# A change to a kernel

A Trainium2 kernel in raw Bass. Each change is traced through the code before it is run; then its result is given, and at the end why.

## The inputs

From the reference program:

~~~python
kernel_name = 'mk_gnn_resnorm_d1_gnn_r32_a27dbc'
_drawn_inputs = setup_inputs
def setup_inputs(seed: int=0):
    np.random.seed(seed)
    _w = jnp.asarray
    def _rec_inputs():
        import jax
        import jax.numpy as jnp
        _gk = jax.random.key(seed)
        x = -0.000202 + 1 * jax.random.normal(jax.random.fold_in(_gk, 1), (25000, 256), jnp.float32)
        src = jax.random.randint(jax.random.fold_in(_gk, 2), (12500,), 0, 25000, jnp.int32)
        dst = jax.random.randint(jax.random.fold_in(_gk, 3), (12500,), 0, 25000, jnp.int32)
        _o = jnp.argsort(dst, stable=True)
        src = src[_o]
        dst = dst[_o]
        edge_attr_256 = -5.16925e-05 + 1.00005 * jax.random.normal(jax.random.fold_in(_gk, 11), (12500, 256), jnp.float32)
        return (x, src, dst, edge_attr_256)
    x, src, dst, edge_attr_256 = _rec_inputs()
    def _L0_gnn_setup():
        import jax, jax.numpy as jnp
        import numpy as np
        N, E, F = (25000, 12500, 256)
        EPS = 1e-05
        def _bn(h, gamma, beta):
            mu = jnp.mean(h, axis=0)
            var = jnp.var(h, axis=0)
            return (h - mu) * jax.lax.rsqrt(var + EPS) * gamma + beta
        key = jax.random.key(seed)
        ks = jax.random.split(key, 8)
        def w(k, shape):
            return jax.random.normal(k, shape, jnp.float32) * 0.05
        return {'x': jax.random.normal(ks[0], (N, F), jnp.float32), 'edge_index': jax.random.randint(ks[1], (2, E), 0, N, dtype=jnp.int32), 'edge_attr': jax.random.normal(ks[2], (E, F), jnp.float32), 'w_full1': w(ks[3], (F, 3 * F)), 'b_full1': jnp.zeros((F,), jnp.float32), 'w_full2': w(ks[4], (F, F)), 'b_full2': jnp.zeros((F,), jnp.float32), 'w_n1': w(ks[5], (F, 3 * F)), 'b_n1': jnp.zeros((F,), jnp.float32), 'w_n2': w(ks[6], (F, F)), 'b_n2': jnp.zeros((F,), jnp.float32), 'gamma_int': jnp.ones((F,), jnp.float32), 'beta_int': jnp.zeros((F,), jnp.float32), 'gamma_bn': jnp.ones((F,), jnp.float32), 'beta_bn': jnp.zeros((F,), jnp.float32)}
    _L0_gnn_all = _L0_gnn_setup()
    _L0_gnn_in = {k: v for k, v in _L0_gnn_all.items() if k in ('w_full1', 'b_full1', 'w_full2', 'b_full2', 'w_n1', 'b_n1', 'w_n2', 'b_n2', 'gamma_int', 'beta_int', 'gamma_bn', 'beta_bn')}
    del _L0_gnn_all
    return {'x': x, 'src': src, 'dst': dst, 'edge_attr_256': edge_attr_256, 'L0_gnn_w_full1': _L0_gnn_in['w_full1'], 'L0_gnn_b_full1': _L0_gnn_in['b_full1'], 'L0_gnn_w_full2': _L0_gnn_in['w_full2'], 'L0_gnn_b_full2': _L0_gnn_in['b_full2'], 'L0_gnn_w_n1': _L0_gnn_in['w_n1'], 'L0_gnn_b_n1': _L0_gnn_in['b_n1'], 'L0_gnn_w_n2': _L0_gnn_in['w_n2'], 'L0_gnn_b_n2': _L0_gnn_in['b_n2'], 'L0_gnn_gamma_int': _L0_gnn_in['gamma_int'], 'L0_gnn_beta_int': _L0_gnn_in['beta_int'], 'L0_gnn_gamma_bn': _L0_gnn_in['gamma_bn'], 'L0_gnn_beta_bn': _L0_gnn_in['beta_bn']}
def setup_inputs(seed=0):
    import zlib
    import numpy as np
    out = dict(_drawn_inputs(seed))
    spreads = {'L0_gnn_b_full1': (0.0, 0.8),
     'L0_gnn_b_full2': (0.0, 0.8),
     'L0_gnn_b_n1': (0.0, 0.295),
     'L0_gnn_b_n2': (0.0, 0.1),
     'L0_gnn_gamma_int': (1.0, 0.6),
     'L0_gnn_beta_int': (0.0, 0.8),
     'L0_gnn_gamma_bn': (1.0, 0.2),
     'L0_gnn_beta_bn': (0.0, 0.1)}
    factors = {}
    for name, (base, spread) in spreads.items():
        noise = np.random.default_rng([zlib.crc32(name.encode()), seed]).standard_normal(out[name].shape)
        drawn = base * np.exp(spread * noise) if base else spread * noise
        out[name] = jnp.asarray(drawn.astype(out[name].dtype))
    for name, factor in factors.items():
        out[name] = (out[name] * factor).astype(out[name].dtype)
    return out
~~~

## The kernel

This version passes the check below. Parts that the changes do not touch are left out, as marked.

~~~python
from contextlib import ExitStack
import concourse.bass as bass
from concourse import mybir
F32 = mybir.dt.float32
F32R = mybir.dt.float32r
I32 = mybir.dt.int32
ALU = mybir.AluOpType
ACT = mybir.ActivationFunctionType
P = 128
EPS = 1e-5
def in_order(eng, body, pieces, ring):
    for first, count in pieces:
        looped = count // ring * ring if count >= 2 * ring else 0
        if looped:
            with eng.Fori(0, looped // ring) as i:
                for u in range(ring):
                    s = first + u
                    body(i * ring + s, s % ring, i + s // ring)
        for s in range(first + looped, first + count):
            body(s, s % ring, s // ring)
def gnn_program(nc, x, src, dst, edge_attr, w_full1, b_full1, w_full2, b_full2,
                w_n1, b_n1, w_n2, b_n2, gamma_int, beta_int, gamma_bn, beta_bn, out):
    N, F = x.shape
# ... lines 24 to 26 left out
    TG = 4
    GE = TG * P
    G = E // GE
# ... lines 30 to 34 left out
    TR = (N + DUMP + 1023) // 1024 * 1024
    ZR = TR // (G + 1) // P
    assert ZR * P * (G + 1) == TR
    RJ = 5
    NJ = N // P
    C = NJ // RJ
    assert C * RJ == NJ
    NTAIL = N - NJ * P
    NMAIN = NJ * P
    RES = 24
    HM = MC * GE + TG * F
    hm_dram = nc.dram_tensor("hm_dram", (G + 1, P, HM), F32, kind="Internal").ap()
    table = nc.dram_tensor("node_table", (TR, F), F32, kind="Internal").ap()
# ... lines 48 to 53 left out
    def sem(name):
        return ctx.enter_context(nc.semaphore(name))
    def rows_of(g):
        return [P] * TG if not (isinstance(g, int) and g == G) else TAIL
    with ctx:
        def keep(name, shape, dt=F32):
            return ctx.enter_context(nc.sbuf_tensor(name, shape, dt))
        bank = ctx.enter_context(nc.psum_tensor("bank", [P, 8, 512], F32))
        ident = keep("ident", [P, P])
        ones = keep("ones", [P, P])
# ... lines 64 to 69 stand in the diff
        passed = {n: sem("passed_" + n) for n in ("sp", "act", "dve", "pool")}
        def pass_waits(eng, n):
            eng.sem_inc(passed[n], 1)
        def bn_coefficients(dve, mean, var, gamma, beta, scale, shift, step, var_done, std_done):
            n = [0]
            def link(ins):
                n[0] += 1
                ins.then_inc(step, 1)
                dve.wait_ge(step, n[0])
            dve.tensor_scalar(var, var, 0.0, EPS, ALU.max, ALU.add).then_inc(var_done, 1)
            dve.wait_ge(std_done, 1)
            link(dve.reciprocal(var, var))
            link(dve.tensor_tensor(scale, var, gamma, ALU.mult))
            link(dve.tensor_tensor(mean, mean, scale, ALU.mult))
            link(dve.tensor_tensor(shift, beta, mean, ALU.subtract))
        def bn_std(act, var, var_done, std_done):
            act.wait_ge(var_done, 1)
            act.activation(var, var, ACT.Sqrt).then_inc(std_done, 1)
        with ExitStack() as s1:
            def sb(name, shape, dt=F32):
                return s1.enter_context(nc.sbuf_tensor(name, shape, dt))
# ... lines 91 to 106 left out
            before = sb("before", [P, GE])
# ... lines 108 to 116 left out
            c_ident, c_ones, c_mask = sem("c_ident"), sem("c_ones"), sem("c_mask")
            c_zero, c_idx = sem("c_zero"), sem("c_idx")
            idx_in, w_in, vec_in = sem("idx_in"), sem("w_in"), sem("vec_in")
            idx_float, idx_turned, idx_ready = sem("idx_float"), sem("idx_turned"), sem("idx_ready")
            w_turned, w_hi, w_lo = sem("w_turned"), sem("w_hi"), sem("w_lo")
            cur_ready = sem("cur_ready")
            land_x = [sem("land_x0"), sem("land_x1")]
            land_e = [sem("land_e0"), sem("land_e1")]
            drow_in = [sem("drow_in0"), sem("drow_in1")]
            turned, hi_ready, lo_ready = sem("turned"), sem("hi_ready"), sem("lo_ready")
# ... lines 127 to 144 left out
            def _(sp):
# ... lines 146 to 151 left out
                def load_rows(g, slot):
                    rows = rows_of(g)
# ... lines 154 to 169 left out
                for to, v in ((b2c, b2[H]), (gamma_c, gamma_int), (beta_c, beta_int)):
                    sp.dma_start(to[:, :], v.rearrange("(c m) -> m c", m=P), allow_slow_non_contiguous=True).then_inc(vec_in, 16)
                for to, v in ((b2b, b2[M]), (gamma_row, gamma_bn), (beta_row, beta_bn)):
                    sp.dma_start(to[:, :], v.rearrange("(o f) -> o f", o=1).to_broadcast([P, F])).then_inc(vec_in, 16)
                load_rows(1, 1)
                sp.wait_ge(c_zero, 1)
                def store(g, slot):
                    sp.wait_ge(taken[H], g * 2 + 2)
                    pass_waits(sp, "sp")
                    sp.wait_ge(taken[M], g * 2 + 2)
                    pass_waits(sp, "sp")
                    sp.dma_start(hm_dram[bass.ds(g, 1), :, :].rearrange("o p n -> (o p) n"),
                                 hm[:, slot, :]).then_inc(stored[slot], 16)
                def body(g, slot, turn):
                    sp.dma_start(table[bass.ds(g * (P * ZR), P * ZR), :].rearrange("(p j) f -> p j f", p=P),
                                 zero[:, :].unsqueeze(1).to_broadcast([P, ZR, F])).then_inc(zeroed, 16)
                    if not (isinstance(g, int) and g == 0):
                        store(g - 1, 1 - slot)
                    if not (isinstance(g, int) and g + 2 > G):
                        sp.wait_ge(turned, KC * g + KC)
                        pass_waits(sp, "sp")
                        sp.wait_ge(counted, g + 1)
                        pass_waits(sp, "sp")
                        load_rows(g + 2, slot)
# ... lines 194 to 205 left out
            def _(pool):
                pool.memset(idx_raw[:, :, :], 0).then_inc(c_idx, 1)
                pool.memset(ident[:, :], 0.0).then_inc(c_ident, 1)
                pool.wait_ge(c_ident, 1)
                pool.affine_select(out=ident[:, :], in_=ident[:, :], compare_op=ALU.not_equal, fill=1.0, base=0,
# ... lines 211 to 216 stand in the diff
                    pool.wait_ge(cur_ready, g + 1)
                    pass_waits(pool, "pool")
                    for kind in range(2):
                        for t, r in enumerate(rows_of(g)):
                            pool.indirect_dma_start(
# ... lines 222 to 231 left out
                pool.iota(lane[:, :, :], pattern=[[0, G + 1], [P, TG]], base=N, channel_multiplier=1).then_inc(lane_made, 1)
                def body(g, slot, turn):
                    if not (isinstance(g, int) and g + 2 > G):
                        pool.wait_ge(turned, KC * g + KC)
                        gather(g + 2, slot)
                in_order(pool, body, [(0, 1), (1, G - 4), (G - 3, 2)], 2)
            @block.scalar
            def _(act):
                for u, (layer, b, k) in enumerate(units):
                    act.wait_ge(w_turned, u + 1)
                    to = (w1hl if layer == 1 else w2hl)[0][:, b, k, :]
                    act.activation(to, bank[:, TURN + u % 2, 0:F], ACT.Copy).then_inc(w_hi, 1)
                act.wait_ge(vec_in, 16 * 8)
                def round_chunk(g, k):
# ... lines 246 to 249 left out
                    act.activation(xT[0][:, k, 0:n], bank[:, TURN + k % 2, 0:n], ACT.Copy).then_inc(hi_ready, 1)
# ... lines 251 to 270 left out
                def body(g, slot, turn):
                    silu(g, H)
                    if not (isinstance(g, int) and g == G):
                        for k in range(KC):
                            round_chunk(g + 1, k)
                    silu(g, M)
                    take_h(g, slot, turn)
# ... lines 278 to 282 left out
            def _(dve):
# ... lines 284 to 312 left out
                def take_m(g, slot):
                    rows = rows_of(g)
# ... lines 315 to 335 left out
                def count_earlier(g, slot, turn):
                    rows = rows_of(g)
# ... lines 338 to 349 left out
                def body(g, slot, turn):
                    split(g, H)
                    if not (isinstance(g, int) and g == 0):
                        take_m(g - 1, 1 - slot)
                        count_h(g - 1, 1 - slot)
                    if not (isinstance(g, int) and g == G):
                        for k in range(KC):
                            rest_chunk(g + 1, k)
                    split(g, M)
                    count_earlier(g, slot, turn)
# ... lines 360 to 386 left out
            def _(pe):
# ... lines 388 to 400 left out
                def turn_chunk(g, k, slot, turn):
                    rows = rows_of(g)
# ... lines 403 to 409 left out
                    kind, half = divmod(k, F // P)
# ... lines 411 to 441 left out
                def layer2_m(g):
                    rows = rows_of(g)
# ... lines 444 to 456 left out
                def body(g, slot, turn):
                    for k in range(KC):
                        layer1(g, H, k)
                    if not (isinstance(g, int) and g == 0):
                        layer2_m(g - 1)
                    for k in range(KC):
                        layer1(g, M, k)
                        if not (isinstance(g, int) and g == G):
                            turn_chunk(g + 1, k, 1 - slot, turn + slot)
                    layer2_h(g)
# ... lines 467 to 471 left out
        with ExitStack() as s2:
            def sb(name, shape, dt=F32):
                return s2.enter_context(nc.sbuf_tensor(name, shape, dt))
# ... lines 475 to 478 left out
            msg = sb("msg", [P, 2, TG, F])
            msg_hl = [sb("msg_hi", [P, 2, TG, F], F32R), sb("msg_lo", [P, 2, TG, F], F32R)]
# ... lines 481 to 483 left out
            group_in = [sem(f"group_in{i}") for i in range(R2)]
            scored, score_turned, msg_ready = sem("scored"), sem("score_turned"), sem("msg_ready")
            msg_hi_ready, msg_lo_ready, same_ready = sem("msg_hi_ready"), sem("msg_lo_ready"), sem("same_ready")
            combined, sums_ready, added = sem("combined"), sem("sums_ready"), sem("added")
            cur2_ready = sem("cur2_ready")
            same_at = [sum(range(b + 1)) * P for b in range(TG)]
            block = s2.enter_context(nc.Block())
            def is_first(g, n=1):
                return isinstance(g, int) and g < n
            def parts_of(g):
                rows = rows_of(g)
                return [(P, slice(0, TG))] if len(rows) == TG else [(r, slice(t, t + 1)) for t, r in enumerate(rows)]
            def edge_banks(first, par):
                return bank[:, first + 2 * par:first + 2 * par + 2, :].rearrange("p b (t f) -> p (b t) f", t=2)
            @block.sync
            def _(sp):
                def load(g, slot):
                    rows = rows_of(g)
# ... lines 502 to 513 left out
                                     .to_broadcast([P, REST])).then_inc(group_in[slot], 16)
                for g in range(R2):
                    load(g, g)
                def body(g, slot, turn):
                    sp.wait_ge(same_ready, g + 1)
# ... lines 519 to 525 stand in the diff
                    par = slot % 2
                    if not is_first(g, 2):
                        dve.wait_ge(msg_lo_ready, g - 1)
                    dve.wait_ge(score_turned, g + 1)
# ... lines 530 to 536 stand in the diff
                    if not is_first(g, 2):
                        dve.wait_ge(combined, g - 1)
                    for b, r in enumerate(rows):
                        n = min((b + 1) * P, GE if len(rows) == TG else REST)
# ... lines 541 to 543 left out
                def low(g, slot):
                    par = slot % 2
# ... lines 546 to 550 left out
                def body(g, slot, turn):
                    low(g, slot)
                    if not (isinstance(g, int) and g == G):
                        message(g + 1, (slot + 1) % R2, turn + (slot + 1) // R2)
                        compare(g + 1, (slot + 1) % R2)
# ... lines 556 to 559 left out
            def _(act):
                def score_of(g, slot, turn):
                    rows = rows_of(g)
                    n = GE if len(rows) == TG else REST
                    act.wait_ge(group_in[slot], turn * 32 + (32 if len(rows) == TG else 64))
# ... lines 565 to 570 left out
                def high(g, slot):
                    par = slot % 2
                    act.wait_ge(msg_ready, g + 1)
                    if not is_first(g, 2):
                        act.wait_ge(combined, g - 1)
                    for r, ts in parts_of(g):
                        last = act.activation(msg_hl[0][0:r, par, ts, :], msg[0:r, par, ts, :], ACT.Copy)
                    last.then_inc(msg_hi_ready, 1)
                def take_sums(g, slot):
                    par = slot % 2
                    act.wait_ge(combined, g + 1)
                    if not is_first(g, 2):
                        act.wait_ge(added, 64 * g - 64)
                    for r, ts in parts_of(g):
# ... lines 585 to 594 stand in the diff
                high(0, 0)
                in_order(act, body, [(0, 2), (2, G - 4), (G - 2, 3)], R2)
            @block.tensor
            def _(pe):
# ... lines 599 to 609 stand in the diff
                    rows, par = rows_of(g), slot % 2
                    pe.wait_ge(same_ready, g + 1)
                    pe.wait_ge(msg_lo_ready, g + 1)
                    if not is_first(g, 2):
                        pe.wait_ge(sums_ready, g - 1)
                    for a, ra in enumerate(rows):
                        for b in range(a, len(rows)):
                            for v in range(2):
                                last = pe.matmul(edge_banks(0, par)[0:ra, a, :],
# ... lines 619 to 643 stand in the diff
                            in_=sums[0:r, slot, t, :], in_offset=None, compute_op=ALU.add).then_inc(added, 16)
                in_order(pool, body, [(0, 1), (1, G - 2), (G - 1, 2)], 2)
                pool.wait_ge(added, 64 * G + 16 * len(TAIL))
        with ExitStack() as s3:
            def sb(name, shape, dt=F32):
                return s3.enter_context(nc.sbuf_tensor(name, shape, dt))
            R = 3
            RT = 2 * R
            W = RJ * F
# ... lines 653 to 655 left out
            xr = sb("xr", [P, R, W])
            ob = sb("ob", [P, R, W])
            unread = sb("unread", [P, W], mybir.dt.bfloat16)
            tail_t = sb("tail_t", [P, F])
            tail_x = sb("tail_x", [P, F])
            tail_o = sb("tail_o", [P, F])
            row_sum = sb("row_sum", [P, RT, RJ])
            row_sq = sb("row_sq", [P, RT, RJ])
            row_mean = sb("row_mean", [P, RT, RJ])
            row_var = sb("row_var", [P, RT, RJ])
            row_rstd = sb("row_rstd", [P, RT, RJ])
            row_shift = sb("row_shift", [P, RT, RJ])
            table_v = table[0:NMAIN, :].rearrange("(p c j) f -> p c (j f)", p=P, c=C)
# ... lines 669 to 675 stand in the diff
                return v[:, bass.ds(c, 1), :].rearrange("p o n -> p (o n)")
            ahead = (RES - 1 - 3) // RT * RT
            PIECES = [(0, 3), (3, ahead), (3 + ahead, RES - 1 - ahead),
                      (RES + 2, (C - 1 - RES - 2) // RT * RT)]
            PIECES.append((sum(PIECES[-1]), C - sum(PIECES[-1])))
            stays = {}
            def chunks_in_order(eng, body):
                for first, count in PIECES:
                    stays["now"] = first < RES
                    in_order(eng, body, [(first, count)], RT)
            def in_res(c):
                return c < RES if isinstance(c, int) else stays["now"]
            def kept(c, slot, part=slice(0, W)):
                if in_res(c):
                    return res[:, bass.ds(c, 1), part].rearrange("p o n -> p (o n)")
# ... lines 691 to 777 stand in the diff
            tail_ready, tail_stored, tail_step, tail_std = sem("tail_ready"), sem("tail_stored"), sem("tail_step"), sem("tail_std")
# ... lines 779 to 784 stand in the diff
                def body(c, slot, turn):
                    if not is_first(c, R):
                        sp.wait_ge(y_ready, c - R + 1)
                        pass_waits(sp, "sp")
                    sp.dma_start(xr[:, slot % R, :], chunk(x_v, c)).then_inc(x_in[slot % R], 16)
# ... lines 790 to 798 stand in the diff
                sp.wait_ge(tail_ready, 1)
                sp.dma_start(out[NMAIN:N, :], tail_o[0:NTAIL, :]).then_inc(tail_stored, 16)
                sp.wait_ge(tail_stored, 16)
                for i in range(R):
                    sp.wait_ge(out_done[i], 16 * ((C - i + R - 1) // R))
            @block.tensor
            def _(pe):
                sums_pe(pe)
                pe.wait_ge(shift_ready, 1)
# ... lines 808 to 821 stand in the diff
                def scale(c, slot, turn):
                    if not in_res(c):
# ... lines 824 to 873 stand in the diff
                    s[0] += 1
# ... lines 875 to 880 stand in the diff
                link(dve.tensor_tensor(tt, tt, n_shift[0:n, :], ALU.add))
                link(dve.tensor_tensor(tt, tt, tail_x[0:n, :], ALU.add))
                link(dve.scalar_tensor_tensor(out=tt, in0=tt, scalar=0.0, in1=tail_x[0:n, :],
                                              op0=ALU.max, op1=ALU.add, accum_out=total))
                link(dve.scalar_tensor_tensor(out=tail_o[0:n, :], in0=tt, scalar=1.0, in1=tt,
                                              op0=ALU.mult, op1=ALU.mult, accum_out=squares))
                link(dve.tensor_scalar(mean, total, 1.0 / F, None, ALU.mult))
                link(dve.tensor_tensor(var, mean, mean, ALU.mult))
                link(dve.scalar_tensor_tensor(out=var, in0=squares, scalar=1.0 / F, in1=var, op0=ALU.mult, op1=ALU.subtract))
                dve.tensor_scalar(var, var, 0.0, EPS, ALU.max, ALU.add).then_inc(tail_var, 1)
# ... lines 891 to 893 left out
                dve.tensor_scalar(tail_o[0:n, :], tt, rstd, None, ALU.mult).then_inc(tail_ready, 1)
            @block.scalar
            def _(act):
                sums_act(act)
                def squares(c, slot):
                    act.wait_ge(y_ready, c + 1)
                    if not is_first(c, 1):
                        act.wait_ge(y_squared, c)
                    pass_waits(act, "act")
                    for j in range(RJ):
                        last = act.activation(unread[:, row(j)], kept(c, slot, row(j)), ACT.Square,
                                              accum_out=row_sq[:, slot, j:j + 1])
                    last.then_inc(y_squared, 1)
                def root(c, slot):
                    act.wait_ge(var_ready, c + 1)
                    act.activation(row_var[:, slot, :], row_var[:, slot, :], ACT.Sqrt).then_inc(std_ready, 1)
                def norm(c, slot, turn):
                    act.wait_ge(coef, c + 1)
# ... lines 912 to 923 stand in the diff
                    squares(c, slot)
                    if not is_first(c, 3):
                        put(c - 3, (slot + RT - 3) % RT)
                    if not is_first(c, 1):
                        root(c - 1, (slot + RT - 1) % RT)
                    if not is_first(c, 2):
                        norm(c - 2, (slot + RT - 2) % RT, turn - (1 if slot < 2 else 0))
# ... lines 931 to 958 left out
~~~

## The check

Each version is built for the chip and then run in the instruction-level simulator with its race detector on. The run must end, and the outputs must be finite and agree with the reference within bounds. A version can fail by a data race, a semaphore race, a deadlock, NaN or inf, wrong values, a read of memory that it has not written, or a refusal by the build. The simulator fills memory that was never written with NaN and refuses most reads of bytes that still belong to an earlier tile. The race detector takes semaphore waits and drains, with what follows from them, as order. Queue order serves between TensorE's matmuls and transposes, except in the row-tile case below; on another engine it does not order a compute instruction's write after an earlier compute instruction's read, whatever the distance. It also counts as data races, when nothing orders them, two engines on one PSUM bank and 32-partition quadrant, reads included; two matmuls from different row tiles of one tiling mode into one bank and quadrant; and two Pool instructions in which different Q7 cores both read or both write the same 16 partitions, the cores being counted from each operand's start partition. A wait on an engine's compute instruction covers its earlier compute instructions. Most reads of SBUF or PSUM bytes last written under another tensor's name are refused, padding included.

## Change 1, to the kernel above

~~~diff
--- before.py
+++ after.py
@@ -64,6 +64,7 @@
         dst_col = keep("dst_col", [P, (G + 1) * TG])
         scatter_idx = keep("scatter_idx", [P, (G + 1) * TG], I32)
         earlier = keep("earlier", [P, (G + 1) * TG])
+        ones_r = keep("ones_r", [P, P], F32R)
         h_scale, h_shift = keep("h_scale", [P, MC]), keep("h_shift", [P, MC])
         n_scale, n_shift = keep("n_scale", [P, F]), keep("n_shift", [P, F])
         gamma_row, beta_row = keep("gamma_row", [P, F]), keep("beta_row", [P, F])
@@ -211,6 +212,7 @@
                                    pattern=[[-1, P]], channel_multiplier=1).then_inc(c_ident, 1)
                 pool.memset(zero[:, :], 0.0).then_inc(c_zero, 1)
                 pool.memset(ones[:, :], 1.0).then_inc(c_ones, 1)
+                pool.memset(ones_r[:, :].bitcast(F32), 1.0).then_inc(c_ones, 1)
                 def gather(g, slot):
                     n = len(rows_of(g))
                     pool.tensor_copy(cur[:, slot, :, 0:n], idx[:, :, bass.ds(g * TG, n)]).then_inc(cur_ready, 1)
@@ -519,7 +521,7 @@
                     pass_waits(sp, "sp")
                     load(g + R2, slot)
                 in_order(sp, body, [(0, G - R2), (G - R2, 1)], R2)
-            SC = 4
+            SC, CS = 4, 6
             @block.vector
             def _(dve):
                 def message(g, slot, turn):
@@ -530,7 +532,7 @@
                     for r, ts in parts_of(g):
                         k = TG if r == P and ts.stop == TG else 1
                         m = hm2[0:r, slot, MC * GE:HM].rearrange("p (t f) -> p t f", f=F)[:, ts, :]
-                        last = dve.tensor_tensor(msg[0:r, par, ts, :], edge_banks(SC, par)[0:r, ts, :], m, ALU.mult)
+                        last = dve.tensor_tensor(msg[0:r, par, ts, :], edge_banks(SC, 0)[0:r, ts, :], m, ALU.mult)
                     last.then_inc(msg_ready, 1)
                 def compare(g, slot):
                     rows = rows_of(g)
@@ -585,10 +587,10 @@
                         last = act.activation(sums[0:r, par, ts, :], edge_banks(0, par)[0:r, ts, :], ACT.Copy)
                     last.then_inc(sums_ready, 1)
                 def body(g, slot, turn):
+                    if not (isinstance(g, int) and g + 1 > G):
+                        high(g + 1, slot + 1)
                     if not (isinstance(g, int) and g + 2 > G):
                         score_of(g + 2, (slot + 2) % R2, turn + (slot + 2) // R2)
-                    if not (isinstance(g, int) and g + 1 > G):
-                        high(g + 1, slot + 1)
                     take_sums(g, slot)
                 score_of(0, 0, 0)
                 score_of(1, 1, 0)
@@ -599,11 +601,11 @@
                 def turn_scores(g, slot):
                     par = slot % 2
                     pe.wait_ge(scored, g + 1)
-                    if not is_first(g, 2):
-                        pe.wait_ge(msg_ready, g - 1)
+                    if not is_first(g, 1):
+                        pe.wait_ge(msg_ready, g)
                     for c in range(MC):
                         for t, r in enumerate(rows_of(g)):
-                            last = pe.transpose(edge_banks(SC, par)[0:r, t, c * P:(c + 1) * P],
+                            last = pe.transpose(edge_banks(SC, 0)[0:r, t, c * P:(c + 1) * P],
                                                 score[:, par, c, t * P:t * P + r], ident[:, :])
                     last.then_inc(score_turned, 1)
                 def combine(g, slot):
@@ -619,25 +621,30 @@
                                                  same[0:rows[b], par, same_at[b] + a * P:same_at[b] + a * P + ra],
                                                  msg_hl[v][0:rows[b], par, b, :],
                                                  start=(b == a and v == 0), stop=(b == len(rows) - 1 and v == 1))
+                    for b, r in enumerate(rows):
+                        for v in range(2):
+                            last = pe.matmul(bank[:, CS, 0:F], ones_r[0:r, :], msg_hl[v][0:r, par, b, :],
+                                             start=(is_first(g, 1) and b == 0 and v == 0),
+                                             stop=(isinstance(g, int) and g == G and b == len(rows) - 1 and v == 1))
                     last.then_inc(combined, 1)
                 def body(g, slot, turn):
+                    if not (isinstance(g, int) and g + 1 > G):
+                        turn_scores(g + 1, 1 - slot)
                     combine(g, slot)
-                    if not (isinstance(g, int) and g + 2 > G):
-                        turn_scores(g + 2, slot)
                 turn_scores(0, 0)
-                turn_scores(1, 1)
                 in_order(pe, body, [(0, 2), (2, G - 4), (G - 2, 3)], 2)
             @block.gpsimd
             def _(pool):
                 def body(g, slot, turn):
                     rows = rows_of(g)
-                    if not is_first(g, 1):
-                        pool.wait_ge(added, 64 * g)
                     pool.tensor_copy(cur2[:, slot, 0:len(rows)], scatter_idx[:, bass.ds(g * TG, len(rows))]).then_inc(cur2_ready, 1)
                     pool.wait_ge(cur2_ready, g + 1)
                     pass_waits(pool, "pool")
                     pool.wait_ge(sums_ready, g + 1)
                     pass_waits(pool, "pool")
+                    if not is_first(g, 1):
+                        pool.wait_ge(added, 64 * g)
+                        pass_waits(pool, "pool")
                     for t, r in enumerate(rows):
                         pool.indirect_dma_start(
                             out=table, out_offset=bass.IndirectOffsetOnAxis(ap=cur2[0:r, slot, t:t + 1], axis=0),
@@ -669,7 +676,6 @@
             x_v = x[0:NMAIN, :].rearrange("(p c j) f -> p c (j f)", p=P, c=C)
             out_v = out[0:NMAIN, :].rearrange("(p c j) f -> p c (j f)", p=P, c=C)
             acc2 = sb("acc2", [P, W])
-            ones_r = sb("ones_r", [64, P], F32R)
             shift_hl = sb("shift_hl", [64, 2 * F], F32R)
             n_mean, n_var = sb("n_mean", [P, F]), sb("n_var", [P, F])
             def chunk(v, c):
@@ -691,87 +697,75 @@
                 return tr[:, slot % RT, part]
             def row(j):
                 return slice(j * F, (j + 1) * F)
-            if True:
-                t_in = [sem(f"t_in{i}") for i in range(RT)]
-                tail_in, sq_ready, sq_summed = sem("tail_in"), sem("sq_ready"), sem("sq_summed")
-                col_summed, tail_sq, sq_zero = sem("col_summed"), sem("tail_sq"), sem("sq_zero")
-                n_step, shift_ready = sem("n_step"), sem("shift_ready")
-                cols_ready, bn2, bn2_var, bn2_std = sem("cols_ready"), sem("bn2"), sem("bn2_var"), sem("bn2_std")
-                def sums_sp(sp):
-                    sp.dma_start(tail_t[0:NTAIL, :], table[NMAIN:N, :]).then_inc(tail_in, 16)
-                    sp.dma_start(tail_x[0:NTAIL, :], x[NMAIN:N, :]).then_inc(tail_in, 16)
-                    def body(c, slot, turn):
-                        if not is_first(c, RT):
-                            sp.wait_ge(sq_ready, c - RT + 1)
-                            sp.wait_ge(col_summed, c - RT + 1)
-                            pass_waits(sp, "sp")
-                        sp.dma_start(kept(c, slot), chunk(table_v, c)).then_inc(t_in[slot], 16)
-                    stays["now"] = True
-                    in_order(sp, body, [(0, RT), (RT, RES - RT)], RT)
-                    stays["now"] = False
-                    in_order(sp, body, [(RES, C - RES)], RT)
-                def sums_act(act):
-                    def body(c, slot, turn):
-                        act.wait_ge(t_in[slot], turn * 16 + 16)
-                        if not is_first(c, R):
-                            act.wait_ge(sq_summed, c - R + 1)
-                        pass_waits(act, "act")
-                        act.activation(ob[:, slot % R, :], kept(c, slot), ACT.Square).then_inc(sq_ready, 1)
-                    chunks_in_order(act, body)
-                    act.wait_ge(tail_in, 32)
-                    act.activation(tail_o[0:NTAIL, :], tail_t[0:NTAIL, :], ACT.Square).then_inc(tail_sq, 1)
-                    bn_std(act, n_var[:, :], bn2_var, bn2_std)
-                def sums_dve(dve):
-                    dve.memset(ones_r[:, :].bitcast(F32), 1.0)
-                    dve.memset(shift_hl[:, :].bitcast(F32), 0.0)
-                    dve.memset(acc2[:, :], 0.0).then_inc(sq_zero, 1)
-                    dve.wait_ge(sq_zero, 1)
-                    def body(c, slot, turn):
-                        dve.wait_ge(sq_ready, c + 1)
-                        if not is_first(c, 1):
-                            dve.wait_ge(sq_summed, c)
-                        dve.tensor_tensor(acc2[:, :], acc2[:, :], ob[:, slot % R, :], ALU.add).then_inc(sq_summed, 1)
-                    chunks_in_order(dve, body)
-                    dve.wait_ge(cols_ready, 1)
-                    dve.tensor_scalar(n_mean[:, :], bank[:, 0, 0:F], 1.0 / N, None, ALU.mult).then_inc(n_step, 1)
-                    dve.wait_ge(n_step, 1)
-                    dve.tensor_tensor(n_var[:, :], n_mean[:, :], n_mean[:, :], ALU.mult).then_inc(n_step, 1)
-                    dve.wait_ge(n_step, 2)
-                    dve.scalar_tensor_tensor(out=n_var[:, :], in0=bank[:, 1, 0:F], scalar=1.0 / N, in1=n_var[:, :],
-                                             op0=ALU.mult, op1=ALU.subtract).then_inc(n_step, 1)
-                    dve.wait_ge(n_step, 3)
-                    bn_coefficients(dve, n_mean[:, :], n_var[:, :], gamma_row[:, :], beta_row[:, :],
-                                    n_scale[:, :], n_shift[:, :], bn2, bn2_var, bn2_std)
-                    for half in range(2):
-                        to = slice(half * F, (half + 1) * F)
-                        for r in (0, 32):
-                            last = dve.tensor_copy(shift_hl[r:r + 1, to], n_shift[r:r + 1, :])
-                    last.then_inc(n_step, 1)
-                    dve.wait_ge(n_step, 4)
-                    for half in range(2):
-                        to = slice(half * F, (half + 1) * F)
-                        last = dve.tensor_tensor(shift_hl[32:33, to], n_shift[32:33, :],
-                                                 shift_hl[32:33, to].bitcast(F32), ALU.subtract)
-                    last.then_inc(shift_ready, 1)
-                def sums_pe(pe):
-                    def body(c, slot, turn):
-                        pe.wait_ge(t_in[slot], turn * 16 + 16)
-                        for j in range(RJ):
-                            last = pe.matmul(bank[:, 0, 0:F], ones[:, :], kept(c, slot, row(j)),
-                                             start=(is_first(c, 1) and j == 0), stop=False)
-                        last.then_inc(col_summed, 1)
-                    chunks_in_order(pe, body)
-                    pe.wait_ge(tail_in, 32)
-                    pe.matmul(bank[:, 0, 0:F], ones[0:NTAIL, :], tail_t[0:NTAIL, :], start=False, stop=True)
-                    pe.wait_ge(tail_sq, 1)
-                    pe.matmul(bank[:, 1, 0:F], ones[0:NTAIL, :], tail_o[0:NTAIL, :], start=True, stop=False)
-                    pe.wait_ge(sq_summed, C)
-                    for j in range(RJ):
-                        last = pe.matmul(bank[:, 1, 0:F], ones[:, :], acc2[:, row(j)], start=False, stop=(j == RJ - 1))
-                    last.then_inc(cols_ready, 1)
+            t_in = [sem(f"t_in{i}") for i in range(RT)]
+            tail_in, sq_ready, sq_summed = sem("tail_in"), sem("sq_ready"), sem("sq_summed")
+            tail_sq, sq_zero = sem("tail_sq"), sem("sq_zero")
+            n_step, shift_ready = sem("n_step"), sem("shift_ready")
+            cols_ready, bn2, bn2_var, bn2_std = sem("cols_ready"), sem("bn2"), sem("bn2_var"), sem("bn2_std")
+            def sums_sp(sp):
+                sp.dma_start(tail_t[0:NTAIL, :], table[NMAIN:N, :]).then_inc(tail_in, 16)
+                sp.dma_start(tail_x[0:NTAIL, :], x[NMAIN:N, :]).then_inc(tail_in, 16)
+                def body(c, slot, turn):
+                    if not is_first(c, RT):
+                        sp.wait_ge(sq_ready, c - RT + 1)
+                        pass_waits(sp, "sp")
+                    sp.dma_start(kept(c, slot), chunk(table_v, c)).then_inc(t_in[slot], 16)
+                stays["now"] = True
+                in_order(sp, body, [(0, RT), (RT, RES - RT)], RT)
+                stays["now"] = False
+                in_order(sp, body, [(RES, C - RES)], RT)
+            def sums_act(act):
+                def body(c, slot, turn):
+                    act.wait_ge(t_in[slot], turn * 16 + 16)
+                    if not is_first(c, R):
+                        act.wait_ge(sq_summed, c - R + 1)
+                    pass_waits(act, "act")
+                    act.activation(ob[:, slot % R, :], kept(c, slot), ACT.Square).then_inc(sq_ready, 1)
+                chunks_in_order(act, body)
+                act.wait_ge(tail_in, 32)
+                act.activation(tail_o[0:NTAIL, :], tail_t[0:NTAIL, :], ACT.Square).then_inc(tail_sq, 1)
+                bn_std(act, n_var[:, :], bn2_var, bn2_std)
+            def sums_dve(dve):
+                dve.memset(shift_hl[:, :].bitcast(F32), 0.0)
+                dve.memset(acc2[:, :], 0.0).then_inc(sq_zero, 1)
+                dve.wait_ge(sq_zero, 1)
+                def body(c, slot, turn):
+                    dve.wait_ge(sq_ready, c + 1)
+                    if not is_first(c, 1):
+                        dve.wait_ge(sq_summed, c)
+                    dve.tensor_tensor(acc2[:, :], acc2[:, :], ob[:, slot % R, :], ALU.add).then_inc(sq_summed, 1)
+                chunks_in_order(dve, body)
+                dve.wait_ge(cols_ready, 1)
+                dve.tensor_scalar(n_mean[:, :], bank[:, CS, 0:F], 1.0 / N, None, ALU.mult).then_inc(n_step, 1)
+                dve.wait_ge(n_step, 1)
+                dve.tensor_tensor(n_var[:, :], n_mean[:, :], n_mean[:, :], ALU.mult).then_inc(n_step, 1)
+                dve.wait_ge(n_step, 2)
+                dve.scalar_tensor_tensor(out=n_var[:, :], in0=bank[:, 1, 0:F], scalar=1.0 / N, in1=n_var[:, :],
+                                         op0=ALU.mult, op1=ALU.subtract).then_inc(n_step, 1)
+                dve.wait_ge(n_step, 3)
+                bn_coefficients(dve, n_mean[:, :], n_var[:, :], gamma_row[:, :], beta_row[:, :],
+                                n_scale[:, :], n_shift[:, :], bn2, bn2_var, bn2_std)
+                for half in range(2):
+                    to = slice(half * F, (half + 1) * F)
+                    for r in (0, 32):
+                        last = dve.tensor_copy(shift_hl[r:r + 1, to], n_shift[r:r + 1, :])
+                last.then_inc(n_step, 1)
+                dve.wait_ge(n_step, 4)
+                for half in range(2):
+                    to = slice(half * F, (half + 1) * F)
+                    last = dve.tensor_tensor(shift_hl[32:33, to], n_shift[32:33, :],
+                                             shift_hl[32:33, to].bitcast(F32), ALU.subtract)
+                last.then_inc(shift_ready, 1)
+            def sums_pe(pe):
+                pe.wait_ge(tail_sq, 1)
+                pe.matmul(bank[:, 1, 0:F], ones[0:NTAIL, :], tail_o[0:NTAIL, :], start=True, stop=False)
+                pe.wait_ge(sq_summed, C)
+                for j in range(RJ):
+                    last = pe.matmul(bank[:, 1, 0:F], ones[:, :], acc2[:, row(j)], start=False, stop=(j == RJ - 1))
+                last.then_inc(cols_ready, 1)
             x_in = [sem(f"x_in{i}") for i in range(R)]
             t_again = [sem(f"t_again{i}") for i in range(RT)]
-            xb_ready, t_scaled, z_ready = sem("xb_ready"), sem("t_scaled"), sem("z_ready")
+            t_scaled, z_ready, normed_dve = sem("t_scaled"), sem("z_ready"), sem("normed_dve")
             y_ready, y_squared, small = sem("y_ready"), sem("y_squared"), sem("small")
             var_ready, std_ready, inverse, coef, normed = sem("var_ready"), sem("std_ready"), sem("inverse"), sem("coef"), sem("normed")
             out_done = [sem(f"out_done{i}") for i in range(R)]
@@ -779,6 +773,7 @@
             tail_var = sem("tail_var")
             block = s3.enter_context(nc.Block())
             XB = [0, 3]
+            NA = 3
             @block.sync
             def _(sp):
                 sums_sp(sp)
@@ -790,9 +785,9 @@
                     if not in_res(c):
                         if isinstance(c, int) and c < RES + RT:
                             sp.wait_ge(sq_ready, C)
-                            sp.wait_ge(col_summed, C)
                         else:
                             sp.wait_ge(normed, c - RT + 1)
+                            sp.wait_ge(normed_dve, c - RT + 1)
                         pass_waits(sp, "sp")
                         sp.dma_start(tr[:, slot, :], chunk(table_v, c)).then_inc(t_again[slot], 16)
                 chunks_in_order(sp, body)
@@ -808,14 +803,19 @@
                 def body(c, slot, turn):
                     pe.wait_ge(x_in[slot % R], turn * 32 + 16 * (slot // R) + 16)
                     if not is_first(c, 2):
-                        pe.wait_ge(z_ready, c - 1)
+                        pe.wait_ge(y_ready, c - 1)
                     for b in range((W + 511) // 512):
                         n = min(512, W - b * 512)
                         o = bank[:, XB[slot % 2] + b, 0:n]
                         pe.matmul(o, ident[:, :], xr[:, slot % R, b * 512:b * 512 + n], start=True, stop=False)
-                        last = pe.matmul(o, ones_r[:, :], shift_hl[:, 0:n], start=False, stop=True)
-                    last.then_inc(xb_ready, 1)
-                in_order(pe, body, [(0, 2), (2, C - 2)], RT)
+                        pe.matmul(o, ones_r[0:64, :], shift_hl[:, 0:n], start=False, stop=False)
+                    pe.wait_ge(t_scaled, c + 1)
+                    for b in range((W + 511) // 512):
+                        n = min(512, W - b * 512)
+                        last = pe.matmul(bank[:, XB[slot % 2] + b, 0:n], ident[:, :], kept(c, slot, slice(b * 512, b * 512 + n)),
+                                         start=False, stop=True)
+                    last.then_inc(z_ready, 1)
+                chunks_in_order(pe, body)
             @block.vector
             def _(dve):
                 sums_dve(dve)
@@ -824,50 +824,69 @@
                         dve.wait_ge(t_again[slot], (turn - RES // RT) * 16 + 16)
                     t = kept(c, slot).rearrange("p (j f) -> p j f", f=F)
                     dve.tensor_tensor(t, t, n_scale[:, :].unsqueeze(1).to_broadcast([P, RJ, F]), ALU.mult).then_inc(t_scaled, 1)
-                def add(c, slot):
-                    dve.wait_ge(t_scaled, c + 1)
-                    dve.wait_ge(xb_ready, c + 1)
-                    b0 = XB[slot % 2]
-                    dve.tensor_tensor(kept(c, slot), kept(c, slot),
-                                      bank[:, b0:b0 + 3, :].rearrange("p b n -> p (b n)")[:, 0:W], ALU.add).then_inc(z_ready, 1)
-                def relu_add(c, slot):
+                def relu_add(c, slot, between):
+                    z = bank[:, XB[slot % 2]:XB[slot % 2] + 3, :].rearrange("p b n -> p (b n)")
                     dve.wait_ge(z_ready, c + 1)
                     for j in range(RJ):
-                        y = kept(c, slot, row(j))
-                        last = dve.scalar_tensor_tensor(out=y, in0=y, scalar=0.0, in1=xr[:, slot % R, row(j)],
+                        last = dve.scalar_tensor_tensor(out=kept(c, slot, row(j)), in0=z[:, row(j)], scalar=0.0,
+                                                        in1=xr[:, slot % R, row(j)],
                                                         op0=ALU.max, op1=ALU.add, accum_out=row_sum[:, slot, j:j + 1])
-                    last.then_inc(y_ready, 1)
-                def variance(c, slot):
-                    dve.wait_ge(y_squared, c + 1)
+                        if j == RJ - 1:
+                            last.then_inc(y_ready, 1)
+                        elif between:
+                            between[j]()
+                def variance_steps(c, slot):
                     mean, var = row_mean[:, slot, :], row_var[:, slot, :]
-                    dve.tensor_scalar(mean, row_sum[:, slot, :], 1.0 / F, None, ALU.mult).then_inc(small, 1)
-                    dve.wait_ge(small, 3 * c + 1)
-                    dve.tensor_tensor(var, mean, mean, ALU.mult).then_inc(small, 1)
-                    dve.wait_ge(small, 3 * c + 2)
-                    dve.scalar_tensor_tensor(out=var, in0=row_sq[:, slot, :], scalar=1.0 / F, in1=var,
-                                             op0=ALU.mult, op1=ALU.subtract).then_inc(small, 1)
-                    dve.wait_ge(small, 3 * c + 3)
-                    dve.tensor_scalar(var, var, 0.0, EPS, ALU.max, ALU.add).then_inc(var_ready, 1)
+                    def mean_of():
+                        dve.wait_ge(y_ready, c + 1)
+                        dve.tensor_scalar(mean, row_sum[:, slot, :], 1.0 / F, None, ALU.mult).then_inc(small, 1)
+                    def mean_squared():
+                        dve.wait_ge(small, 3 * c + 1)
+                        dve.tensor_tensor(var, mean, mean, ALU.mult).then_inc(small, 1)
+                    def variance():
+                        dve.wait_ge(y_squared, c + 1)
+                        dve.wait_ge(small, 3 * c + 2)
+                        dve.scalar_tensor_tensor(out=var, in0=row_sq[:, slot, :], scalar=1.0 / F, in1=var,
+                                                 op0=ALU.mult, op1=ALU.subtract).then_inc(small, 1)
+                    def guarded():
+                        dve.wait_ge(small, 3 * c + 3)
+                        dve.tensor_scalar(var, var, 0.0, EPS, ALU.max, ALU.add).then_inc(var_ready, 1)
+                    return [mean_of, mean_squared, variance, guarded]
                 def invert(c, slot):
                     dve.wait_ge(std_ready, c + 1)
                     dve.reciprocal(row_rstd[:, slot, :], row_var[:, slot, :]).then_inc(inverse, 1)
+                def shift_of(c, slot):
                     dve.wait_ge(inverse, c + 1)
                     dve.scalar_tensor_tensor(out=row_shift[:, slot, :], in0=row_mean[:, slot, :], scalar=-1.0,
                                              in1=row_rstd[:, slot, :], op0=ALU.mult, op1=ALU.mult).then_inc(coef, 1)
+                def norm(c, slot, turn):
+                    dve.wait_ge(coef, c + 1)
+                    if not is_first(c, R):
+                        dve.wait_ge(out_done[slot % R], turn * 32 + 16 * (slot // R))
+                    pass_waits(dve, "dve")
+                    for j in range(NA, RJ):
+                        last = dve.tensor_scalar(ob[:, slot % R, row(j)], kept(c, slot, row(j)), row_rstd[:, slot, j:j + 1],
+                                                 row_shift[:, slot, j:j + 1], ALU.mult, ALU.add)
+                    last.then_inc(normed_dve, 1)
                 def body(c, slot, turn):
+                    two_back = c - 2, (slot + RT - 2) % RT
+                    if not is_first(c, 2):
+                        invert(*two_back)
                     if not (isinstance(c, int) and c == C - 1):
                         scale(c + 1, (slot + 1) % RT, turn + (slot + 1) // RT)
                     if not is_first(c, 2):
-                        invert(c - 2, (slot + RT - 2) % RT)
-                    add(c, slot)
-                    relu_add(c, slot)
-                    if not is_first(c, 1):
-                        variance(c - 1, (slot + RT - 1) % RT)
+                        shift_of(*two_back)
+                    relu_add(c, slot, [] if is_first(c, 1) else variance_steps(c - 1, (slot + RT - 1) % RT))
+                    if not is_first(c, 2):
+                        norm(*two_back, turn - (1 if slot < 2 else 0))
                 scale(0, 0, 0)
                 chunks_in_order(dve, body)
-                invert(C - 2, (C - 2) % RT)
-                variance(C - 1, (C - 1) % RT)
-                invert(C - 1, (C - 1) % RT)
+                for step in variance_steps(C - 1, (C - 1) % RT):
+                    step()
+                for c in (C - 2, C - 1):
+                    invert(c, c % RT)
+                    shift_of(c, c % RT)
+                    norm(c, c % RT, c // RT)
                 n = NTAIL
                 s = [0]
                 def link(ins):
@@ -875,6 +894,7 @@
                     ins.then_inc(tail_step, 1)
                     dve.wait_ge(tail_step, s[0])
                 dve.wait_ge(normed, C)
+                dve.wait_ge(normed_dve, C)
                 total, squares, mean, var, rstd = (v[0:n, 0, 0:1] for v in (row_sum, row_sq, row_mean, row_var, row_rstd))
                 tt = tail_t[0:n, :]
                 link(dve.tensor_tensor(tt, tt, n_scale[0:n, :], ALU.mult))
@@ -912,12 +932,13 @@
                     if not is_first(c, R):
                         act.wait_ge(out_done[slot % R], turn * 32 + 16 * (slot // R))
                     pass_waits(act, "act")
-                    for j in range(RJ):
+                    for j in range(NA):
                         last = act.activation(ob[:, slot % R, row(j)], kept(c, slot, row(j)), ACT.Identity,
                                               bias=row_shift[:, slot, j:j + 1], scale=row_rstd[:, slot, j:j + 1])
                     last.then_inc(normed, 1)
                 def put(c, slot):
                     act.wait_ge(normed, c + 1)
+                    act.wait_ge(normed_dve, c + 1)
                     pass_waits(act, "act")
                     act.dma_start(chunk(out_v, c), ob[:, slot % R, :]).then_inc(out_done[slot % R], 16)
                 def body(c, slot, turn):
~~~

### Trace

1. Hunks in order.
 - `ones_r` becomes a kept `[P, P]` F32R tensor: 512 B per partition in every stage, replacing the `[64, P]` one of stage 3.
 - Pool memsets it, with a second increment of `c_ones`.
 - Stage 2 score PSUM goes from banks 4-7 to banks 4-5. `CS = 6` is new.
 - ACT runs `high(g+1)` before `score_of(g+2)`. PE runs `turn_scores(g+1)` before `combine(g)`.
 - `combine` adds matmuls into bank 6, `ones_r` against `msg_hl`.
 - Pool's wait on `added` moves after the copy to `cur2`.
 - Stage 3 drops the column-sum matmuls and `col_summed`. The mean now comes from bank 6.
 - PE adds the scaled table rows in PSUM. DVE's `relu_add` reads PSUM, with variance steps between rows.
 - Norm is split: ACT rows 0-2, DVE rows 3-4, with `normed_dve`.

2. Numbers: E=12500, GE=512, G=24, tail rows [128, 84]; NJ=195, C=39, RES=24, RT=6, R=3, W=1280. PIECES are (0,3), (3,18), (21,5), (26,12), (38,1). Only (3,18) and (26,12) loop.

3. `ones_r`: who writes it before `combine`? Pool's memset of all 128 partitions in stage 1, through the same F32 bitcast that DVE used. Later Pool work waits `cur_ready`, incremented by Pool's later copy, which covers the memset, and PE reads it only in the next Block. The two `c_ones` increments come from one engine in order; a wait for 1 still means `ones` is done. No wait on `c_ones` is in the printed lines. `ones_r[0:64, :]` in stage 3 lies inside it. The stage 1 space total cannot be formed; growth is 512 B.

4. Score banks: can `turn_scores(g+1)` overwrite banks 4-5 before `message(g)` reads them? For g'=g+1 it waits `msg_ready, g'`, so messages 0..g'-1 are finished. `message(g')` waits `score_turned, g'+1`. g'=1 waits 2, g'=12 waits 13, g'=24 waits 25. Closed both ways. Sum banks are 0-1 or 2-3, and bank 6 has no other user in stage 2.

5. Is there a cycle between PE, ACT and DVE? PE turns 0; DVE makes message 0 and compare 0; ACT, having scored 0 and 1, does `high(0)`. PE body 0: turn 1 needs scored 2 and msg_ready 1. DVE: low 0, then message 1. PE combines 0. ACT body 0: `high(1)` needs msg_ready 2, met; then score 2, and sums 0 after combined 1. PE body 1: turn 2 needs scored 3, msg_ready 2. Middle trip g: PE needs scored g+2, made in ACT body g-1 after `high(g)`, whose msg_ready g+1 comes from DVE body g-1, whose score_turned g+1 comes from PE body g-1. The chain goes back a trip. At g=24 both next-group branches drop out. No cycle.

6. Buffers of that loop: `score[par]` for g+2 is written after `high(g+1)`, whose `msg_ready` g+2 implies `score_turned` g+2, so turn g is over whatever the left-out wait says. `msg_hl[0]` is rewritten by `high(g+1)` after combined g, and `combined` now sits on the last bank 6 matmul, so the new reads are covered. `msg_hl[1]` is rewritten by low(g) after `compare(g)` waited combined g-1. `hm2` reloads wait `same_ready`, which follows message and score of that group.

7. Does bank 6 hold the column sum? Start is true only for g=0, b=0, v=0; piece (0,2) is unrolled, so g is an int there. Other starts clear other banks: the Trainium skill's PSUM page limits the clear to the 2 KiB bank and written quadrants. Every message row enters once as hi and lo, tail with `ones_r[0:84]`. The table receives each message's per-destination sum, provided repeats go to dump rows at `base=N` and up; the index arithmetic is left out, but those rows lie outside `table[0:N]`. The old sum covered exactly rows 0..N-1. Equal up to rounding.

8. Pool: the copy to `cur2[slot]` for g now precedes the wait for `added` 64g. Could scatter g-2 still read the indices? Body g-1 already waited 64(g-1), covering scatters 0..g-2. Scatter g itself still follows 64g, so accumulates of different groups never overlap; the skill's DMA page requires that wait. ACT's wait for 64(g-1) cannot be filled by scatter g-1, which starts only after that value.

9. Stage 3 sums: SP reloads `tr` after `sq_ready` alone. ACT is now the only reader of `kept` in that pass, so removing `col_summed` leaves no reader uncovered. `tail_t` and `tail_x`: ACT waits `tail_in` 32, then `tail_sq`, PE, `cols_ready`, DVE. Squares go to bank 1 with start on the tail matmul; DVE reads banks 6 and 1 before `shift_ready`, and PE's body starts after it.

10. PE second pass: banks 0-2 or 3-5. Chunk c waits `y_ready, c - 1`, so `relu_add(c-2)` has read those banks. Three matmuls per bank: start, add, then after `t_scaled, c + 1` the table part. Column slices 0:512, 512:1024, 1024:1280 match both sides. `z_ready` c+1 precedes DVE's overwrite of `kept(c)`, so PE's read is over. Looping now goes through `chunks_in_order`, so `in_res` is right: (3,18) resident, (26,12) streaming, 21..25 ints. DVE's c+1 and c-2 in loops stay at 4..21 and 24..35, on the same side.

11. `relu_add`: one PSUM input and one SBUF input, legal, and each 256-column row stays in one bank. `between[j]` runs for j=0..3, four steps, matching the list. `small` reaches 3(c-1)+3 for chunk c-1. `mean_of` waits `y_ready` of that chunk, which DVE itself already made.

12. Cycle in the pipeline? DVE body c: `invert(c-2)` needs ACT `root(c-2)` in ACT body c-1, which needs var_ready from DVE body c-1. `variance(c-1)` needs `squares(c-1)`, after y_ready c. `norm(c-2)` needs `put(c-5)` from ACT body c-2, which needs DVE norm in body c-3. `scale(c+1)` needs SP's load, gated on norms of c-5 and `y_ready` c-1. All go back. Epilogue: variance 38, then norms 37 and 38; 38 needs put 35, in ACT body 38. ACT's epilogue is left out, but normed_dve for 37 precedes `invert(38)`, so either common order works.

13. `ob`: DVE writes columns 768:1280, ACT 0:768, disjoint. Both wait `out_done`, and the next put needs `normed` and `normed_dve`, so no later increment can meet either wait. For chunk 37, slot 1, turn 6: 192, the twelve earlier puts of index 1. DVE's own old reads of `ob` are ordered by `sq_summed`, PE and `cols_ready`. SP for c=26 takes the loop branch: normed 21 implies the sum pass ended, so chunk 38's first-pass use of slot 2 is over.

14. Small rows: `row_rstd[slot]` is reused six chunks later. ACT's old norm precedes the `std_ready` that DVE waits on; DVE's own reads precede `y_ready` values it waited for. The tail waits both norm counts at 39.

15. Weighing: no fault in the printed lines. The riskiest new access is PE's read of `kept(c)` between DVE's scale and overwrite, closed by `pe.wait_ge(t_scaled, c + 1)` and `dve.wait_ge(z_ready, c + 1)`. What remains is stage 1 space. The forecast is a pass.

Verdict before the run: it passes the check (chance of passing: 88 in 100).

### Result

The version passed the check.

## Why change 1 passed

A near version failed with a data race:

~~~text
RaceCondition: Single-core race (core 0)
READ(row_sum) without proper synchronization with prior op WRITE(row_sum) which is DVE instruction #789, but this READ is only synchronized with DVE instructions through #788.
Prior Instruction I-3915 : DVE TensorScalarPtr wait:S[z_ready]>=1 out=[dt.float32@res_set:[[30720, 128], [1, 256]], dt.float32@row_sum_set:[[30, 128], [1, 1]]] in=[dt.float32@bank_set:[[4096, 128], [1, 256]], 0, dt.float32@xr_set:[[3840, 128], [1, 256]]] op0=AluOpType.max reverse0=False op1=AluOpType.add reverse1=False apply_transpose=False is_tensor_scalar_addr=False is_scalar_tensor_tensor=True is_tensor_tensor_scan=False negate_second_output=False 
[cut]
~~~

From that version to this one:

~~~diff
--- before.py
+++ after.py
@@ -839,4 +839,5 @@
                     mean, var = row_mean[:, slot, :], row_var[:, slot, :]
                     def mean_of():
+                        dve.wait_ge(y_ready, c + 1)
                         dve.tensor_scalar(mean, row_sum[:, slot, :], 1.0 / F, None, ALU.mult).then_inc(small, 1)
                     def mean_squared():
~~~

The easiest place to break is the new interleaving. `between[j]()` puts `mean_of` for chunk c-1 straight after row 0 of `relu_add(c)`. It reads `row_sum[:, slot, :]`, which five `accum_out` writes on the same engine filled in the previous trip. The old `variance` opened with `dve.wait_ge(y_squared, c + 1)`, which followed ACT's squares and so `y_ready`. That wait now sits two steps later, so `mean_of` needs its own `dve.wait_ge(y_ready, c + 1)`. The increment is on row 4, and a wait covers the engine's earlier instructions, so all five sums are covered.

The near version lacks exactly that line. Its message names READ(`row_sum`) against DVE #789, an op waiting `z_ready>=1`, likely row 0 of chunk 0. It is ordered only through #788, likely `scale(1)`: before the read, DVE waits `z_ready` 2, which PE raises after `t_scaled` 2. That proves `scale(1)` but not the row sums behind it.

The deciding rule comes from the message and the check: issue order on DVE does not order this read after the write. The Trainium skill's VectorE page agrees that the DRAIN does not make a same-engine read-after-write safe, but reports that one intervening DVE op removed the stale read. Row 0 of the next chunk intervenes here, so harm on a chip is not run and unclear.

The trace in hindsight. The forecast was right. Step 11 decides it: it quotes `mean_of` waiting `y_ready`. It treats that wait only as one already satisfied, and does not say that for chunk 0 it alone orders the reads of `row_sum` once the `y_squared` wait has moved to the third step. Step 15 names `kept(c)` as the riskiest access instead, a real risk, properly closed by `t_scaled` and `z_ready`.

Recounted: pieces (0,3), (3,18), (21,5), (26,12), (38,1); 192 for chunk 37; `normed` 21 for c=26. 

Steps 3, 7 and 12 leaned on left-out lines: stage 1 space, the dump-row arithmetic, and ACT's epilogue. The pass settles that these build, end and agree in the simulator.

To carry over. When a block of VectorE steps is split and interleaved with other work, check that each step moved ahead of the block's old wait still has a wait covering the same-engine results it reads, including `accum_out` columns.
